# A change to a kernel

A Trainium2 kernel in raw Bass. Each change is traced through the code before it is run; then its result is given, and at the end why.

## The inputs

The reference program's inputs, by name, type and shape:

~~~text
dense_ctx: float32 [2048, 16]
ids: int32 [2048, 40]
tbl_0: float32 [1000, 32]
tbl_1: float32 [12500, 32]
tbl_2: float32 [1250, 32]
tbl_3: float32 [1250, 32]
tbl_4: float32 [12500, 32]
tbl_5: float32 [125000, 32]
tbl_6: float32 [125000, 32]
tbl_7: float32 [125000, 32]
tbl_8: float32 [12500, 32]
tbl_9: float32 [1250, 32]
tbl_10: float32 [1000, 32]
tbl_11: float32 [12500, 32]
tbl_12: float32 [12500, 32]
tbl_13: float32 [12500, 32]
tbl_14: float32 [125000, 32]
tbl_15: float32 [125000, 32]
tbl_16: float32 [1250, 32]
tbl_17: float32 [125000, 32]
tbl_18: float32 [12500, 32]
tbl_19: float32 [12500, 32]
tbl_20: float32 [12500, 32]
tbl_21: float32 [12500, 32]
tbl_22: float32 [1250, 32]
tbl_23: float32 [1250, 32]
tbl_24: float32 [1000, 32]
tbl_25: float32 [12500, 32]
tbl_26: float32 [12500, 32]
tbl_27: float32 [1250, 32]
tbl_28: float32 [1250, 32]
tbl_29: float32 [12500, 32]
tbl_30: float32 [1000, 32]
tbl_31: float32 [12500, 32]
tbl_32: float32 [12500, 32]
tbl_33: float32 [12500, 32]
tbl_34: float32 [1000, 32]
tbl_35: float32 [12500, 32]
tbl_36: float32 [1250, 32]
tbl_37: float32 [1250, 32]
tbl_38: float32 [1000, 32]
tbl_39: float32 [1000, 32]
W_top1: float32 [796, 512]
b_top1: float32 [512]
W_top2: float32 [512, 256]
b_top2: float32 [256]
W_top3: float32 [256, 1]
L0_rec_bilinear_matrices: float32 [780, 32, 32]
~~~

## The kernel

This version passes the check below. Parts that the changes do not touch are left out, as marked.

~~~python
import numpy as np
import concourse.bass as bass
import concourse.mybir as mybir
from contextlib import ExitStack
F32 = mybir.dt.float32
F16 = mybir.dt.float16
BF16 = mybir.dt.bfloat16
I32 = mybir.dt.int32
ALU = mybir.AluOpType
ACT = mybir.ActivationFunctionType
P = 128
FIELDS, DIM = 40, 32
BATCH, DENSE = 2048, 16
H1, H2 = 512, 256
CF = P // DIM
CHUNKS = FIELDS // CF
PAIRS = FIELDS * (FIELDS - 1) // 2
ROWS = [256, 512, 512, 512, 256]
OFF = [sum(ROWS[:o]) for o in range(len(ROWS))]
BLOCKS = len(ROWS)
NB = max(ROWS)
SUBS = NB // P
assert sum(ROWS) == BATCH
CHUNK_OF_STEP = [CHUNKS - 1 - c for c in range(CHUNKS)]
def units_of(a):
    twin = [(a, a)] if a % 2 == 0 else []
    across = [(a, J) for J in range(CHUNKS - 1, a, -1)]
    return across + twin if a else twin + across
UNITS = [u for a in CHUNK_OF_STEP for u in units_of(a)]
NU = len(UNITS)
FIRST_UNIT = {c: UNITS.index(units_of(a)[0]) for c, a in enumerate(CHUNK_OF_STEP) if units_of(a)}
UPT = 8
ZT = (NU + UPT - 1) // UPT
DENSE_SLOT = UPT - 1
assert NU % UPT < UPT and NU % UPT and DENSE == CF * CF
def slot_runs():
    runs = []
    for t in range(ZT):
        ks = range(t * UPT, min(NU, (t + 1) * UPT))
        for a in CHUNK_OF_STEP:
            js = [UNITS[k][1] for k in ks if UNITS[k][0] == a]
            first = min([k for k in ks if UNITS[k][0] == a], default=0) - t * UPT
            if a in js:
                runs.append((t, a, a, a, first))
                js.remove(a)
                first += 1
            if js:
                runs.append((t, a, min(js), max(js), first))
    return runs
RUNS = slot_runs()
SLOT = {(a, J): slot + J - lo for _, a, lo, hi, slot in RUNS for J in range(lo, hi + 1)}
assert len(SLOT) == NU
CYCLES, FIRST_CYCLE = [], []
for _o in range(BLOCKS):
    _k = 0
    FIRST_CYCLE.append(len(CYCLES))
    while _k < NU:
        _ks = [_k]
        while (len(_ks) * ROWS[_o] < NB and _ks[-1] + 1 < NU and (_ks[-1] + 1) % UPT
               and UNITS[_ks[-1] + 1][0] == UNITS[_k][0]):
            _ks.append(_ks[-1] + 1)
        CYCLES.append((_o, _ks))
        _k += len(_ks)
G = len(CYCLES)
FIRST_CYCLE.append(G)
CYCLE_OF = {(o, k): g for g, (o, ks) in enumerate(CYCLES) for k in ks}
def pair(i, j):
    return i * (FIELDS - 1) - i * (i - 1) // 2 + (j - i - 1)
W_WIDTH = [P * len(units_of(a)) for a in CHUNK_OF_STEP]
W_START = [sum(W_WIDTH[:c]) for c in range(CHUNKS)]
W_COLS = sum(W_WIDTH)
def w_col(a, J):
    return W_START[CHUNK_OF_STEP.index(a)] + P * (J - a - (a % 2))
def back_pairs(a):
    return [(CF - 1 - f, CF - 1 - g, pair(CF * (a + 1) + f, CF * (a + 1) + g))
            for f in range(CF) for g in range(f + 1, CF)]
W_LOADS = [0 if a == CHUNKS - 1 else CF + (len(back_pairs(a)) if a % 2 == 0 else 0) for a in CHUNK_OF_STEP]
W1_LOADS = []
for _t, _a, _lo, _hi, _slot in RUNS:
    for _i in range(CF * _a, CF * _a + CF):
        _j = max(CF * _lo, _i + 1)
        if _j < CF * _hi + CF:
            W1_LOADS.append((_t, DIM * (_i - CF * _a) + CF * _slot + _j - CF * _lo, pair(_i, _j), CF * _hi + CF - _j))
    if _lo == _a:
        for _r, _q, _p in back_pairs(_a):
            W1_LOADS.append((_t, DIM * _r + CF * _slot + _q, _p, 1))
for _r in range(CF):
# ... lines 88 to 100 stand in the diff
MISC_AT = {g: [] for g in range(-1, G)}
def depth(job):
    return KC if job[0] == "look" else MLP_DEPTH[job[2]]
def place(jobs, first, last):
    weight = {job: 3 * NB if job[0] == "look" else 4 * ROWS[job[1]] for job in jobs}
    total = sum(weight[job] * depth(job) for job in jobs)
    done = 0
    for job in jobs:
        JOBS.append(job)
        for i in range(depth(job)):
            MISC_AT[first + done * (last - first) // total].append(job + (i,))
# ... lines 112 to 136 stand in the diff
FIRST_TURN = [min(n for n, t in enumerate(TURNS) if t[0] == o) for o in range(BLOCKS)]
TWINS = [(o, a) for o in range(BLOCKS) for a in CHUNK_OF_STEP if a % 2 == 0]
TWIN_CYCLE = [CYCLE_OF[(o, UNITS.index((a, a)))] for o, a in TWINS]
TWIN_AT = {g: [] for g in range(-2, G)}
MIX_AT = {g: [] for g in range(-2, G)}
def turn_cycle(o, J):
    return next((g for g in TURN_AT if (o, CHUNK_OF_STEP.index(J)) in TURN_AT[g]), -2)
for _n, (_o, _a) in enumerate(TWINS):
# ... lines 145 to 150 stand in the diff
    if 0 <= _g + 1 < G:
# ... lines 152 to 163 stand in the diff
            return ctx.enter_context(nc.sbuf_tensor(name, shape, dt))
        def ps(name, shape):
            return ctx.enter_context(nc.psum_tensor(name, shape, F32))
        def sem(name):
            return ctx.enter_context(nc.semaphore(name))
        NL = len(LOOKED)
# ... lines 170 to 183 stand in the diff
        z = sb("z", [P, Z_SLOTS, NB])
        W1 = sb("W1", [P, ZT, H1])
        W2 = sb("W2", [P, H1 // P, H2])
        W3 = sb("W3", [P, H2 // P])
        b1 = sb("b1", [P, H1 // P])
# ... lines 189 to 203 stand in the diff
        select = sb("select", [P, 2 * DIM - CF])
        idx_rows = nc.dram_tensor("idx_rows", (NL, BATCH), F16).ap()
        U = ps("U", [P, 2 * U_SLOTS, NB])
        bank_z = ps("bank_z", [P, NB])
# ... lines 208 to 213 stand in the diff
        hi_split, rest_made, mid_split, mid_rest_made, low_split = (
            sem("hi_split"), sem("rest_made"), sem("mid_split"), sem("mid_rest_made"), sem("low_split"))
# ... lines 216 to 227 stand in the diff
        z_kept, z_read = sem("z_kept"), sem("z_read")
        mlp_full, misc_kept = sem("mlp_full"), sem("misc_kept")
        y_stored = sem("y_stored")
# ... lines 231 to 241 stand in the diff
            o, i = divmod(n, len(RINGED))
            return 2 * (CYCLE_OF[(o, UNITS.index((0, RINGED[i])))] + 1)
# ... lines 244 to 250 stand in the diff
            sp.dma_start(idx[:, 0:ROWS[0] // P, :], tiles[:, 0:ROWS[0] // P, :]).then_inc(ids_loaded, 16)
            def load_W(c):
                a = CHUNK_OF_STEP[c]
                for r in range(CF):
                    i = CF * a + r
                    first = i + 1 if a % 2 == 0 else CF * a + CF
                    at = w_col(a, a) + (r + 1) * DIM if a % 2 == 0 else w_col(a, a + 1)
                    if first < FIELDS:
                        sp.dma_start(W[r * DIM:(r + 1) * DIM, at:W_START[c] + W_WIDTH[c]
                                       ].rearrange("d (j e) -> d j e", e=DIM),
                                     bil[pair(i, first):pair(i, FIELDS - 1) + 1].rearrange("j d e -> d j e")
                                     ).then_inc(W_landed[c], 16)
                for r, q, p in back_pairs(a) if a % 2 == 0 else []:
# ... lines 264 to 274 stand in the diff
                for t in range(ROWS[o] // P):
                    sp.dma_start(dense[:, t, :, CF * DENSE_SLOT:],
                                 dense_ctx[OFF[o] + t * P:OFF[o] + t * P + P, :].rearrange("p (r s) -> p r s", s=CF)
                                 ).then_inc(dense_loaded, 16)
            def store_y(o):
                sp.wait_ge(misc_kept, JOB[("mlp", o, RESULTS - 1)] + 1)
                sp.dma_start(out[OFF[o]:OFF[o] + ROWS[o], :].rearrange("n o -> o n"), y[0:1, 0:ROWS[o]]
                             ).then_inc(y_stored, 16)
            load_tab(sp, 0, 36)
            load_tab(sp, 0, 37)
            sp.wait_ge(stage_zeroed, 1)
            load_tab(sp, 0, 38)
            load_tab(sp, 0, 39)
# ... lines 288 to 321 stand in the diff
        @block.gpsimd
        def _(pool):
            nc.gpsimd.memset(ident[:], 0.0).then_inc(ident_made, 1)
            nc.gpsimd.iota(row_of_i[:], pattern=[[1, KC]], base=0, channel_multiplier=KC).then_inc(row_of_made, 1)
            pool.wait_ge(ident_made, 1)
# ... lines 327 to 340 stand in the diff
                                ap=idx[:, OFF[o] // P + t, field:field + 1], axis=0),
                        ).then_inc(gathered[n % R_SLOTS], 16)
        @block.scalar
# ... lines 344 to 357 stand in the diff
                act.wait_ge(summed, CYCLE_OF[(o, min(NU, t * UPT + UPT) - 1)] + 1)
                at = o * ZT + t
                if at >= Z_SLOTS:
                    earlier, part = divmod(at - Z_SLOTS, ZT)
                    if part < ZT - 1:
                        act.wait_ge(z_read, earlier * (ZT - 1) + part + 1)
                    else:
                        act.wait_ge(mlp_full, earlier * RESULTS + H1 // P)
                nc.scalar.activation(z[:, at % Z_SLOTS, 0:ROWS[o]], bank_z[:, 0:ROWS[o]], ACT.Copy
                                     ).then_inc(z_kept, 1)
            def keep_turn(o, c):
# ... lines 369 to 394 stand in the diff
                    act.wait_ge(multiplied, 2 * (TWIN_CYCLE[n - 1] + 1))
                wait_kept(o, a + 1)
                for r in range(CF):
                    nc.scalar.activation(x_twin[r * DIM:(r + 1) * DIM, 1, 0:N],
                                         x_of(o, a + 1)[(CF - 1 - r) * DIM:(CF - r) * DIM, :], ACT.Copy)
                for r in range(2):
                    nc.scalar.activation(x_twin[r * DIM:(r + 1) * DIM, 0, 0:N],
                                         x_of(o, a + 1)[(CF - 1 - r) * DIM:(CF - r) * DIM, :], ACT.Copy)
            def mix_twin(n):
                (o, a), N = TWINS[n], ROWS[TWINS[n][0]]
                wait_kept(o, a)
                nc.scalar.activation(x_twin[2 * DIM:, 0, 0:N], x_of(o, a)[2 * DIM:, :], ACT.Copy
                                     ).then_inc(twin_copied, 1)
            def keep_mlp(o, j, bank):
                N = ROWS[o]
                act.wait_ge(mlp_full, o * RESULTS + j + 1)
                if j < H1 // P:
                    done = nc.scalar.activation(h1[:, j, 0:N], bank[:, 0:N], ACT.Relu, bias=b1[:, j:j + 1])
                elif j < RESULTS - 1:
                    m = j - H1 // P
                    done = nc.scalar.activation(h2[:, m, 0:N], bank[:, 0:N], ACT.Relu, bias=b2[:, m:m + 1])
                else:
                    if o:
                        act.wait_ge(y_stored, o * 16)
                    done = nc.scalar.activation(y[0:1, 0:N], bank[0:1, 0:N], ACT.Copy)
                done.then_inc(misc_kept, 1)
            act.wait_ge(wide_full, 1)
            nc.scalar.activation(idx_wide[0][:, :, 0:ROWS[0]].rearrange("p (b s) n -> p b s n", s=2),
                                 U[0:KP, 4:6, :].rearrange("p b (s n) -> p b s n", s=2), ACT.Copy
                                 ).then_inc(wide_made, 1)
            split_hi(0)
            split_mid(0)
            act.wait_ge(idx_T_full, 1)
            nc.scalar.activation(idx_T, U[0:NL, 0:BATCH // NB, :].rearrange("p b n -> p (b n)"), ACT.Copy
                                 ).then_inc(idx_T_made, 1)
            act.wait_ge(idx_T_made, 1)
            act.dma_start(idx_rows[:, :], idx_T).then_inc(idx_stored, 16)
            keep_look(0, 0)
            split_hi(1)
            nc.scalar.activation(dense[:].rearrange("p t r d -> p t (r d)"),
                                 ident[:].unsqueeze(1).to_broadcast([P, SUBS, P]), ACT.Copy, scale=0.0)
            nc.scalar.activation(W1[:].rearrange("p t n -> p (t n)").rearrange("p (b n) -> p b n", n=P),
# ... lines 437 to 444 stand in the diff
                        keep_z(o, ks[-1] // UPT)
                if g == G:
                    break
                for kind, o, j, i in MISC_AT.get(g, []):
                    if i == JOB_PARTS[(kind, o, j)] - 1:
                        if kind == "look":
                            keep_look(o, j)
                        else:
                            keep_mlp(o, j, misc)
# ... lines 454 to 459 left out
            for j in range(RESULTS):
                keep_mlp(BLOCKS - 1, j, misc if j == 0 else U[:, j - 1, :])
        @block.vector
        def _(dve):
            nc.vector.memset(stage[0][3 * DIM:, 2:4, :], 0.0)
            nc.vector.memset(stage[1][3 * DIM:, 0:1, :], 0.0).then_inc(stage_zeroed, 1)
            dve.wait_ge(ident_made, 2)
# ... lines 467 to 504 stand in the diff
                N = ROWS[o]
                at = 2 * (U_USE[("half", g, h)] % U_SLOTS)
                to = prod[:, (2 * g + h) % P_SLOTS]
                if 2 * g + h >= P_SLOTS:
                    dve.wait_ge(summed, (2 * g + h - P_SLOTS) // 2 + 1)
                dve.wait_ge(U_made, 2 * g + h + 1)
                Js = [UNITS[k][1] for k in ks]
                m = 0
                while m < len(ks):
                    n = 1
                    if UNITS[ks[m]][0] == Js[m]:
                        if h == 0:
                            nc.vector.tensor_tensor(to[:, 0, m * N:(m + 1) * N], U[:, at, m * N:(m + 1) * N],
                                                    x_of(o, Js[m]), ALU.mult)
                            last = nc.vector.tensor_tensor(to[:, 1, m * N:(m + 1) * N],
                                                           U[:, at + 1, m * N:(m + 1) * N],
                                                           x_twin[:, 0, 0:N], ALU.mult)
                        else:
                            last = nc.vector.tensor_tensor(to[:, :, m * N:(m + 1) * N],
                                                           U[:, at:at + 2, m * N:(m + 1) * N],
                                                           x_twin[:, :, 0:N], ALU.mult)
                    else:
                        while (m + n < len(ks) and UNITS[ks[m + n]][0] != Js[m + n]
                               and Js[m] in RINGED and Js[m + n] in RINGED
# ... lines 529 to 532 left out
                        else:
                            xs = x_of(o, Js[m]).unsqueeze(1)
                        last = nc.vector.tensor_tensor(
                            to[:, :, m * N:(m + n) * N].rearrange("p r (m n) -> p r m n", m=n),
                            U[:, at:at + 2, m * N:(m + n) * N].rearrange("p r (m n) -> p r m n", m=n),
                            xs.unsqueeze(1).to_broadcast([P, 2, n, N]), ALU.mult)
                    m += n
                last.then_inc(multiplied, 1)
            dve.wait_ge(row_of_f_made, 1)
            for k in range(ONES):
# ... lines 543 to 549 stand in the diff
            nc.vector.memset(select[:], 0.0).then_inc(select_zeroed, 1)
            dve.wait_ge(select_zeroed, 1)
            for s in range(CF):
                at = CF * (UPT - 1) + s
                last = nc.vector.memset(select[s * DIM:(s + 1) * DIM, at:at + 1], 1.0)
            last.then_inc(constants, 1)
            for g in range(-1, G):
# ... lines 557 to 582 stand in the diff
                                                start=(k == 0 and part == 0), stop=(k == KC - 1 and part == 2),
                                                skip_group_check=True)
                last.then_inc(ones_used, 1)
            def wait_U(user):
                n = U_USE[user]
                if n >= U_SLOTS:
                    prior = U_USERS[n - U_SLOTS]
                    if prior[0] == "half":
                        pe.wait_ge(multiplied, 2 * prior[1] + prior[2] + 1)
                    else:
                        pe.wait_ge(turn_kept, TURN[prior[1:]] + 1)
                return 2 * (n % U_SLOTS)
            def turn(o, c):
                n = TURN[(o, c)]
# ... lines 597 to 607 stand in the diff
                last.then_inc(turned, 1)
            def project(g):
                o, ks = CYCLES[g]
# ... lines 611 to 621 stand in the diff
                    if UNITS[k] == (a, a):
                        pe.wait_ge(twin_copied, TWINS.index((o, a)) + 1)
                for h in range(2):
                    at = wait_U(("half", g, h))
                    for m, k in enumerate(ks):
                        at_W = w_col(a, UNITS[k][1])
                        for r in (2 * h, 2 * h + 1):
                            row = slice(r * DIM, (r + 1) * DIM)
                            if UNITS[k] != (a, a):
                                last = nc.tensor.matmul(U[:, at + r % 2, m * N:(m + 1) * N], W[row, at_W:at_W + P],
                                                        x_of(o, a)[row, :], start=True, stop=True,
                                                        skip_group_check=True)
                                continue
                            for side in range(2):
                                own = side == 0 and r == 0 or side == 1 and r < CF - 1
                                x = x_of(o, a)[row, :] if own else x_twin[row, 1, 0:N]
                                last = nc.tensor.matmul(U[side * P // 2:(side + 1) * P // 2, at + r % 2,
                                                          m * N:(m + 1) * N],
                                                        W[row, at_W + side * P // 2:at_W + (side + 1) * P // 2], x,
                                                        start=True, stop=True, skip_group_check=True)
                    last.then_inc(U_made, 1)
            def sum_up(g):
                o, ks = CYCLES[g]
                N, t = ROWS[o], ks[0] // UPT
                if ks[0] % UPT == 0 and g:
                    pe.wait_ge(z_kept, o * ZT + t)
                pe.wait_ge(multiplied, 2 * g + 2)
                for m, k in enumerate(ks):
                    slot = SLOT[UNITS[k]]
                    sel = select[:, CF * (UPT - 1 - slot):CF * (UPT - 1 - slot) + DIM]
                    for r in range(CF):
                        last = nc.tensor.matmul(bank_z[r * DIM:(r + 1) * DIM, 0:N], sel,
                                                prod[:, (2 * g + r // 2) % P_SLOTS, r % 2, m * N:(m + 1) * N],
                                                start=(k == t * UPT), stop=(k % UPT == UPT - 1),
                                                skip_group_check=True)
                if ks[-1] == NU - 1:
                    pe.wait_ge(dense_loaded, 16 * sum(ROWS[:o + 1]) // P)
                    for h in range(N // P):
                        for r in range(CF):
                            last = nc.tensor.matmul(bank_z[r * DIM:(r + 1) * DIM, h * P:(h + 1) * P],
                                                    dense[:, h, r, :], ident[:], start=False, stop=True,
                                                    skip_group_check=True)
                last.then_inc(summed, 1)
            def mlp(o, j, t, bank):
                N, depth = ROWS[o], MLP_DEPTH[j]
                if o == 0 and j == 0 and t == 0:
                    pe.wait_ge(mlp_loaded, 16 * MLP_LOADS)
                if j == 0:
                    pe.wait_ge(z_kept, o * ZT + t + 1)
                for q in range(CF if j < RESULTS - 1 else 1):
                    if j < H1 // P:
                        lhs = W1[:, t, j * P + q * DIM:j * P + (q + 1) * DIM]
                        rhs = z[:, (o * ZT + t) % Z_SLOTS, 0:N]
                    elif j < RESULTS - 1:
                        m = j - H1 // P
                        lhs = W2[:, t, m * P + q * DIM:m * P + (q + 1) * DIM]
                        rhs = h1[:, t, 0:N]
                    else:
                        lhs, rhs = W3[:, t:t + 1], h2[:, t, 0:N]
                    res = bank[q * DIM:(q + 1) * DIM, 0:N] if j < RESULTS - 1 else bank[0:1, 0:N]
                    last = nc.tensor.matmul(res, lhs, rhs, start=(t == 0), stop=(t == depth - 1),
                                            skip_group_check=True)
                if t == depth - 1:
                    last.then_inc(mlp_full, 1)
                elif j == H1 // P - 1:
                    last.then_inc(z_read, 1)
            pe.wait_ge(ident_h_made, 1)
            pe.wait_ge(idx_h_made, 1)
            for s in range(CF):
                for t in range(ROWS[0] // P):
                    last = nc.tensor.matmul(U[0:KP, 4 + s // 2, (s % 2 * (ROWS[0] // P) + t) * P:][:, 0:P],
                                            idx_h[:, t, s:s + 1].to_broadcast([P, KP]), ident_h[:],
# ... lines 694 to 700 stand in the diff
            last.then_inc(idx_T_full, 1)
            for k in range(KC):
                look(0, 0, k)
            pe.wait_ge(constants, 1)
            pe.wait_ge(idx_T_made, 1)
            for g in range(-2, G):
                if 0 <= g + 1 < G:
# ... lines 708 to 710 left out
                for kind, o, j, i in MISC_AT.get(g, []):
                    if kind == "look":
                        look(o, j, i)
                    else:
                        if i == 0:
                            pe.wait_ge(misc_kept, JOB[(kind, o, j)])
                        mlp(o, j, i, misc)
                for o, c in TURN_AT[g]:
                    turn(o, c)
            o, n = BLOCKS - 1, JOB[("mlp", BLOCKS - 1, 0)]
            pe.wait_ge(misc_kept, n)
            for t in range(ZT - 1):
                mlp(o, 0, t, misc)
            sum_up(G - 1)
            for j in range(1, H1 // P):
                for t in range(ZT - 1):
                    mlp(o, j, t, U[:, j - 1, :])
            for j in range(H1 // P):
                mlp(o, j, ZT - 1, misc if j == 0 else U[:, j - 1, :])
            for t in range(H1 // P):
                pe.wait_ge(misc_kept, n + t + 1)
                for j in (4, 5):
                    mlp(o, j, t, U[:, j - 1, :])
            for t in range(H2 // P):
                pe.wait_ge(misc_kept, n + 4 + t + 1)
                mlp(o, 6, t, U[:, 5, :])
def kernel(**inputs):
# ... lines 738 to 741 left out
    for name, value in inputs.items():
# ... lines 743 to 745 left out
    out = nc.dram_tensor("out_y", (BATCH, 1), F32, kind="ExternalOutput").ap()
    dlrm_tower(nc, args["dense_ctx"], args["ids"], [args[f"tbl_{f}"] for f in range(FIELDS)], args["W_top1"],
# ... lines 748 to 750 left out
~~~

## The check

Each version is built for the chip and then run in the instruction-level simulator with its race detector on. The run must end, and the outputs must be finite and agree with the reference within bounds. A version can fail by a data race, a semaphore race, a deadlock, NaN or inf, wrong values, a read of memory that it has not written, or a refusal by the build. The simulator fills memory that was never written with NaN and refuses most reads of bytes that still belong to an earlier tile.

## Change 1, to the kernel above

~~~diff
--- before.py
+++ after.py
@@ -88,13 +88,28 @@
     W1_LOADS.append((ZT - 1, DIM * _r + CF * DENSE_SLOT, PAIRS + CF * _r, CF))
 MLP_LOADS = len(W1_LOADS) + 4
 KC, KP = 10, 125
-LOOKED = [36, 37, 38, 39, 0, 2, 3]
-GROUPS = [(9, [36, 37, 38, 39]), (0, [0, 2, 3])]
-VOCAB = {36: 1250, 37: 1250, 38: 1000, 39: 1000, 0: 1000, 2: 1250, 3: 1250}
-GATHERED = [[f for f in range(CF) if CF * a + f not in LOOKED] for a in CHUNK_OF_STEP]
-GROUP_OF_STEP = {CHUNK_OF_STEP.index(a): q for q, (a, _) in enumerate(GROUPS)}
-RINGED = [J for J in CHUNK_OF_STEP if J not in [a for a, _ in GROUPS]]
-LOOK_COL = {(o, J): sum(ROWS[:o]) * len(GROUPS) + ROWS[o] * q for o in range(BLOCKS) for q, (J, _) in enumerate(GROUPS)}
+GROUPS = [[36, 37, 38, 39], [0, 2, 3], [24, 9, 22, 23], [28, 30, 27]]
+LOOKED = [f for fs in GROUPS for f in fs]
+VOCAB = {36: 1250, 37: 1250, 38: 1000, 39: 1000, 0: 1000, 2: 1250, 3: 1250, 24: 1000, 9: 1250, 22: 1250, 23: 1250,
+         28: 1250, 30: 1000, 27: 1250}
+FIRST_LOOK = [0, 0, 1, 1]
+SPLIT_ORDER = [0, 1, 3, 2]
+SPLIT_AT = {1: 1, 3: 4, 2: 7}
+def looks_of(o, J):
+    return [q for q, fs in enumerate(GROUPS) if o >= FIRST_LOOK[q] and any(f // CF == J for f in fs)]
+def gathered_fields(o, a):
+    return [f for f in range(CF) if not any(CF * a + f in GROUPS[q] for q in looks_of(o, a))]
+GATHERED = {(o, c): gathered_fields(o, a) for o in range(BLOCKS) for c, a in enumerate(CHUNK_OF_STEP)}
+def pieces(fields):
+    found = []
+    for f in fields:
+        J, q = f // CF, f % CF
+        if found and found[-1][0] == J and found[-1][2] == q and found[-1][1] != 1:
+            found[-1] = (J, found[-1][1], q + 1)
+        else:
+            found.append((J, q, q + 1))
+    return found
+RINGED = CHUNK_OF_STEP[1:-1]
 MLP_DEPTH = [ZT] * (H1 // P) + [H1 // P] * (H2 // P) + [H2 // P]
 RESULTS = len(MLP_DEPTH)
 JOBS = [("look", 0, 0)]
@@ -112,25 +127,23 @@
             done += weight[job]
 def mlp_jobs(o, js=range(RESULTS)):
     return [("mlp", o, j) for j in js]
-place([("look", o, q) for o, q in ((1, 0), (0, 1), (2, 0), (1, 1), (3, 0))], 0, FIRST_CYCLE[1])
-place(mlp_jobs(0, (0, 1)) + [("look", 2, 1)] + mlp_jobs(0, (2, 3)) + [("look", 4, 0)] + mlp_jobs(0, (4, 5))
-      + [("look", 3, 1)] + mlp_jobs(0, (6,)) + [("look", 4, 1)], FIRST_CYCLE[1], FIRST_CYCLE[2] - 1)
-for _o in range(2, BLOCKS):
-    place(mlp_jobs(_o - 1), FIRST_CYCLE[_o], FIRST_CYCLE[_o + 1] - 1)
+place([("look", 0, 1), ("look", 1, 0), ("look", 1, 3), ("look", 1, 2)], 0, FIRST_CYCLE[1])
+for _o in range(1, BLOCKS):
+    _mlp, _next = mlp_jobs(_o - 1), _o + 1 < BLOCKS
+    place(_mlp[:2] + [("look", _o, 1)] + _mlp[2:4] + [("look", _o + 1, 0)] * _next + _mlp[4:]
+          + [("look", _o + 1, 3), ("look", _o + 1, 2)] * _next, FIRST_CYCLE[_o], FIRST_CYCLE[_o + 1] - 1)
 for _j in range(RESULTS):
     JOBS.append(("mlp", BLOCKS - 1, _j))
 JOB = {job: n for n, job in enumerate(JOBS)}
 JOB_PARTS = {job: depth(job) for job in JOBS}
 LOOK_ORDER = [job[1:] for job in JOBS if job[0] == "look"]
 LOOK_PART = {(o, q, k): n * KC + k for n, (o, q) in enumerate(LOOK_ORDER) for k in range(KC)}
-assert len(LOOK_ORDER) == len(GROUPS) * BLOCKS
-WIDE_ORDER = [[o for o, g in LOOK_ORDER if g == q] for q in range(len(GROUPS))]
-assert all(w == list(range(BLOCKS)) for w in WIDE_ORDER)
-TABS_SPLIT_AT = 1
+assert all(LOOK_ORDER.index((o, q)) >= 0 for q in range(len(GROUPS)) for o in range(FIRST_LOOK[q], BLOCKS))
+SPLIT = {q: n for n, q in enumerate(SPLIT_ORDER)}
 TURN_AT = {g: [] for g in range(-2, G)}
 for _o in range(BLOCKS):
     for _c in range(CHUNKS):
-        if GATHERED[_c]:
+        if GATHERED[(_o, _c)]:
             TURN_AT[max(-2, CYCLE_OF[(_o, FIRST_UNIT[_c])] - (3 if _o else 2))].append((_o, _c))
 TURNS = [t for g in range(-2, G) for t in TURN_AT[g]]
 TURN = {t: n for n, t in enumerate(TURNS)}
@@ -145,6 +158,7 @@
     _mix = max(turn_cycle(_o, _a), TWIN_CYCLE[_n] - 3)
     MIX_AT[_mix].append(_n)
     TWIN_AT[min(_mix, max(turn_cycle(_o, _a + 1), TWIN_CYCLE[_n - 1] + 1 if _n else -2))].append(_n)
+BURST, PAUSE = 8, 3
 U_SLOTS = 3
 U_USERS = []
 for _g in range(-2, G):
@@ -152,12 +166,12 @@
         U_USERS += [("half", _g + 1, 0), ("half", _g + 1, 1)]
     U_USERS += [("turn",) + t for t in TURN_AT[_g]]
 U_USE = {user: n for n, user in enumerate(U_USERS)}
-X_SLOTS, R_SLOTS, P_SLOTS, Z_SLOTS, ONES = 10, 12, 6, 10, 4
-assert all(sum(m[0] == "look" for m in ms) <= ONES // 2 for ms in MISC_AT.values())
+X_SLOTS, R_SLOTS, P_SLOTS, Z_SLOTS, ONES = 10, 8, 6, 10, 4
+assert all(sum(m[0] == "look" for m in ms) < ONES for ms in MISC_AT.values())
 def x_slot(o, J):
     return (o * len(RINGED) + RINGED.index(J)) % X_SLOTS
 def turned_with(slot, n):
-    return sum((ROWS[o] // P) * len(GATHERED[c]) for o, c in TURNS[:n + 1] if TURN[(o, c)] % R_SLOTS == slot)
+    return sum((ROWS[o] // P) * len(GATHERED[(o, c)]) for o, c in TURNS[:n + 1] if TURN[(o, c)] % R_SLOTS == slot)
 def dlrm_tower(nc, dense_ctx, ids, tables, W_top1, b_top1, W_top2, b_top2, W_top3, bil, out):
     with ExitStack() as ctx:
         def sb(name, shape, dt=F32):
@@ -170,14 +184,14 @@
         idx = sb("idx", [P, BATCH // P, FIELDS], I32)
         idx_h = sb("idx_h", [P, BATCH // P, NL], F16)
         ident_h = sb("ident_h", [P, P], F16)
-        idx_wide = [sb(f"idx_wide{q}", [KP, len(fs), NB], F16) for q, (_, fs) in enumerate(GROUPS)]
+        idx_wide = [sb(f"idx_wide{n}", [KP, CF, NB], F16) for n in range(2)]
         row_of = sb("row_of", [P, KC])
         row_of_i = sb("row_of_i", [P, KC], I32)
         tabs = sb("tabs", [P, NL, 3, KC * DIM], BF16)
         ones = sb("ones", [KP, ONES, CF, NB], BF16)
         rows = sb("rows", [P, R_SLOTS, SUBS, CF, DIM])
         x_T = sb("x_T", [P, X_SLOTS, NB])
-        x_look = sb("x_look", [P, BATCH * len(GROUPS)])
+        x_look = sb("x_look", [P, 3, NB])
         x_twin = sb("x_twin", [P, 2, NB])
         W = sb("W", [P, W_COLS])
         prod = sb("prod", [P, P_SLOTS, 2, NB])
@@ -189,15 +203,14 @@
         b2 = sb("b2", [P, H2 // P])
         h1 = sb("h1", [P, H1 // P, NB])
         h2 = sb("h2", [P, H2 // P, NB])
-        y = sb("y", [1, NB])
+        y = sb("y", [P, NB])
         prods = prod[:].rearrange("p s r n -> p (s r n)")
         spare_z = z[:, ZT:, :].rearrange("p s n -> p (s n)")
-        spare_h = h2[:].rearrange("p m n -> p (m n)")
-        T0, T1 = (len(fs) * KC * DIM for _, fs in GROUPS)
-        stage = [prods[:, 0:T0].rearrange("p (f n) -> p f n", n=KC * DIM),
-                 spare_z[:, 0:T1].rearrange("p (f n) -> p f n", n=KC * DIM)]
-        rest = [prods[:, T0:2 * T0].rearrange("p (f n) -> p f n", n=KC * DIM),
-                spare_h[:, 0:T1].rearrange("p (f n) -> p f n", n=KC * DIM)]
+        spare_h, spare_h1, spare_W = (t[:].rearrange("p m n -> p (m n)") for t in (h2, h1, W2))
+        TABS = [len(fs) * KC * DIM for fs in GROUPS]
+        stage = [prods[:, 0:TABS[0]], spare_z[:, 0:TABS[1]], spare_h1[:, 0:TABS[2]], spare_W[:, 0:TABS[3]]]
+        rest = [prods[:, TABS[0]:2 * TABS[0]], spare_h[:, 0:TABS[1]], spare_z[:, 0:TABS[2]], spare_h[:, 0:TABS[3]]]
+        stage, rest = ([t.rearrange("p (f n) -> p f n", n=KC * DIM) for t in ts] for ts in (stage, rest))
         idx_T = h1[:].rearrange("p m n -> p (m n)")[0:NL, :].bitcast(F16)[:, 0:BATCH]
         dense = sb("dense", [P, SUBS, CF, DIM])
         ident = sb("ident", [P, P])
@@ -208,6 +221,7 @@
         misc = ps("misc", [P, NB])
         ids_loaded, ids_rest_loaded = sem("ids_loaded"), sem("ids_rest_loaded")
         W_zeroed, stage_zeroed, W1_zeroed = sem("W_zeroed"), sem("stage_zeroed"), sem("W1_zeroed")
+        late_stage_zeroed = sem("late_stage_zeroed")
         select_zeroed, constants = sem("select_zeroed"), sem("constants")
         ident_made, row_of_made = sem("ident_made"), sem("row_of_made")
         tabs_landed = [sem(f"tabs_landed{q}") for q in range(len(GROUPS))]
@@ -216,12 +230,12 @@
         idx_h_made, idx_h_rest_made, idx_T_full, idx_T_made = sem("idx_h_made"), sem("idx_h_rest_made"), sem("idx_T_full"), sem("idx_T_made")
         ident_h_made, wide_full, wide_made = sem("ident_h_made"), sem("wide_full"), sem("wide_made")
         idx_stored = sem("idx_stored")
-        wide_landed = [sem(f"wide_landed{q}") for q in range(len(GROUPS))]
+        wide_landed = [sem(f"wide_landed{n}") for n in range(2)]
         row_of_f_made = sem("row_of_f_made")
         ones_made, ones_used = sem("ones_made"), sem("ones_used")
         gathered = [sem(f"gathered{s}") for s in range(R_SLOTS)]
         turned, turn_kept = sem("turned"), sem("turn_kept")
-        twin_copied = sem("twin_copied")
+        twin_copied, paused = sem("twin_copied"), sem("paused")
         W_landed = [sem(f"W_landed{c}") for c in range(CHUNKS)]
         mlp_loaded = sem("mlp_loaded")
         U_made, multiplied, summed = sem("U_made"), sem("multiplied"), sem("summed")
@@ -231,11 +245,11 @@
         dense_loaded = sem("dense_loaded")
         block = ctx.enter_context(nc.Block())
         def load_tab(queue, q, f):
-            queue.dma_start(stage[q][0:VOCAB[f] // KC, GROUPS[q][1].index(f), :],
+            queue.dma_start(stage[q][0:VOCAB[f] // KC, GROUPS[q].index(f), :],
                             tables[f].rearrange("(p k) d -> p (k d)", k=KC)).then_inc(tabs_landed[q], 16)
         def group_cols(q):
-            at = LOOKED.index(GROUPS[q][1][0])
-            return slice(at, at + len(GROUPS[q][1]))
+            at = LOOKED.index(GROUPS[q][0])
+            return slice(at, at + len(GROUPS[q]))
         def tab_cols(h):
             return slice(h * KC // 2 * DIM, (h + 1) * KC // 2 * DIM)
         def last_use(n):
@@ -244,7 +258,14 @@
         def x_of(o, J):
             if J in RINGED:
                 return x_T[:, x_slot(o, J), 0:ROWS[o]]
-            return x_look[:, LOOK_COL[(o, J)]:LOOK_COL[(o, J)] + ROWS[o]]
+            return x_look[:, o % 2 if J else 2, 0:ROWS[o]]
+        def free_of(o, J):
+            if J in RINGED:
+                n = o * len(RINGED) + RINGED.index(J) - X_SLOTS
+                return last_use(n) if n >= 0 else 0
+            if J == 0:
+                return 2 * FIRST_CYCLE[o]
+            return 2 * (CYCLE_OF[(o - 2, UNITS.index((0, J)))] + 1) if o > 1 else 0
         @block.sync
         def _(sp):
             tiles = ids.rearrange("(t p) f -> p t f", p=P)
@@ -264,11 +285,12 @@
                     at = w_col(a, a) + q * DIM
                     sp.dma_start(W[r * DIM:(r + 1) * DIM, at:at + DIM], bil[p]).then_inc(W_landed[c], 16)
             def load_wide(o, q):
-                if o:
-                    sp.wait_ge(ones_made, (LOOK_ORDER.index((o - 1, q)) + 1) * KC)
-                sp.dma_start(idx_wide[q][:, :, 0:ROWS[o]],
+                n = LOOK_ORDER.index((o, q))
+                if n > 1:
+                    sp.wait_ge(ones_made, (n - 1) * KC)
+                sp.dma_start(idx_wide[n % 2][:, 0:len(GROUPS[q]), 0:ROWS[o]],
                              idx_rows[group_cols(q), OFF[o]:OFF[o] + ROWS[o]].partition_broadcast(KP)
-                             ).then_inc(wide_landed[q], 16)
+                             ).then_inc(wide_landed[n % 2], 16)
             def load_dense(o):
                 if o:
                     sp.wait_ge(summed, FIRST_CYCLE[o])
@@ -288,34 +310,40 @@
             sp.dma_start(idx[:, ROWS[0] // P:, :], tiles[:, ROWS[0] // P:, :]).then_inc(ids_rest_loaded, 16)
             sp.wait_ge(W_zeroed, 1)
             load_W(1)
-            for f in GROUPS[1][1]:
+            for f in GROUPS[1]:
                 load_tab(sp, 1, f)
             load_W(2)
             sp.wait_ge(idx_stored, 16)
+            load_wide(0, 1)
             load_wide(1, 0)
-            load_wide(0, 1)
             load_W(3)
             load_W(4)
+            sp.wait_ge(late_stage_zeroed, 1)
+            for q in (3, 2):
+                for f in GROUPS[q]:
+                    load_tab(sp, q, f)
             sp.wait_ge(W1_zeroed, 1)
             load_dense(0)
-            load_wide(2, 0)
             for c in range(5, CHUNKS):
                 load_W(c)
-            load_wide(1, 1)
-            load_wide(3, 0)
-            for t, row, at, m in W1_LOADS:
+            load_wide(1, 3)
+            for t, row, at, m in W1_LOADS[:len(W1_LOADS) // 2]:
                 sp.dma_start(W1[row:row + m, t, :], W_top1[at:at + m, :]).then_inc(mlp_loaded, 16)
+            load_wide(1, 2)
+            for t, row, at, m in W1_LOADS[len(W1_LOADS) // 2:]:
+                sp.dma_start(W1[row:row + m, t, :], W_top1[at:at + m, :]).then_inc(mlp_loaded, 16)
+            sp.wait_ge(rest_made, 2 * SPLIT[3] + 2)
             sp.dma_start(W2[:], W_top2.rearrange("(m p) n -> p m n", p=P)).then_inc(mlp_loaded, 16)
             with nc.allow_non_contiguous_dma(reason="biases and output column, a few values"):
                 sp.dma_start(W3[:], W_top3.rearrange("(m p) o -> p (m o)", p=P)).then_inc(mlp_loaded, 16)
                 sp.dma_start(b1[:], b_top1.rearrange("(m p) -> p m", p=P)).then_inc(mlp_loaded, 16)
                 sp.dma_start(b2[:], b_top2.rearrange("(m p) -> p m", p=P)).then_inc(mlp_loaded, 16)
-            load_wide(2, 1)
-            load_wide(4, 0)
-            load_wide(3, 1)
-            load_wide(4, 1)
             for o in range(1, BLOCKS):
+                load_wide(o, 1)
                 load_dense(o)
+                if o + 1 < BLOCKS:
+                    for q in (0, 3, 2):
+                        load_wide(o + 1, q)
                 store_y(o - 1)
             store_y(BLOCKS - 1)
             sp.wait_ge(y_stored, 16 * BLOCKS)
@@ -327,14 +355,27 @@
             nc.gpsimd.affine_select(out=ident[:], in_=ident[:], compare_op=ALU.not_equal, fill=1.0, base=0,
                                     pattern=[[-1, P]], channel_multiplier=1).then_inc(ident_made, 1)
             pool.wait_ge(ids_loaded, 16)
+            pool.wait_ge(ident_made, 2)
+            begun = pauses = 0
             for n, (o, c) in enumerate(TURNS):
                 if n >= R_SLOTS:
                     pool.wait_ge(turned, n - R_SLOTS + 1)
-                for f in GATHERED[c]:
+                left = ROWS[o] // P * len(GATHERED[(o, c)]) - 1
+                for f in GATHERED[(o, c)]:
                     field = CF * CHUNK_OF_STEP[c] + f
-                    if n == FIRST_TURN[1] and f == GATHERED[c][0]:
+                    if n == FIRST_TURN[1] and f == GATHERED[(o, c)][0]:
                         pool.wait_ge(ids_rest_loaded, 16)
                     for t in range(ROWS[o] // P):
+                        if begun and begun % BURST == 0:
+                            pool.wait_ge(gathered[slot], landed)
+                            for _ in range(PAUSE):
+                                if pauses:
+                                    pool.wait_ge(paused, pauses)
+                                nc.gpsimd.memset(y[DIM:2 * DIM, :], 0.0).then_inc(paused, 1)
+                                pauses += 1
+                        begun += 1
+                        slot, landed = n % R_SLOTS, 16 * (turned_with(n % R_SLOTS, n) - left)
+                        left -= 1
                         nc.gpsimd.indirect_dma_start(
                             out=rows[:, n % R_SLOTS, t, f, :], out_offset=None, in_=tables[field][:, :],
                             in_offset=bass.IndirectOffsetOnAxis(
@@ -344,14 +385,14 @@
         def _(act):
             def split_hi(q):
                 fs = group_cols(q)
-                act.wait_ge(tabs_landed[q], 16 * len(GROUPS[q][1]))
+                act.wait_ge(tabs_landed[q], 16 * len(GROUPS[q]))
                 for h in range(2):
                     nc.scalar.activation(tabs[0:KP, fs, 0, tab_cols(h)], stage[q][0:KP, :, tab_cols(h)], ACT.Copy
                                          ).then_inc(hi_split, 1)
             def split_mid(q):
                 fs = group_cols(q)
                 for h in range(2):
-                    act.wait_ge(rest_made, 2 * q + h + 1)
+                    act.wait_ge(rest_made, 2 * SPLIT[q] + h + 1)
                     nc.scalar.activation(tabs[0:KP, fs, 1, tab_cols(h)], rest[q][0:KP, :, tab_cols(h)], ACT.Copy
                                          ).then_inc(mid_split, 1)
             def keep_z(o, t):
@@ -369,26 +410,27 @@
                 n, N = TURN[(o, c)], ROWS[o]
                 at = 2 * (U_USE[("turn", o, c)] % U_SLOTS)
                 J = CHUNK_OF_STEP[c]
-                if J in RINGED and o * len(RINGED) + RINGED.index(J) >= X_SLOTS:
-                    act.wait_ge(multiplied, last_use(o * len(RINGED) + RINGED.index(J) - X_SLOTS))
+                if free_of(o, J):
+                    act.wait_ge(multiplied, free_of(o, J))
                 act.wait_ge(turned, n + 1)
-                lo, hi = DIM * GATHERED[c][0], DIM * GATHERED[c][-1] + DIM
-                nc.scalar.activation(x_of(o, J)[lo:hi, :], U[lo:hi, at, 0:N], ACT.Copy).then_inc(turn_kept, 1)
+                for _, lo, hi in pieces([CF * J + f for f in GATHERED[(o, c)]]):
+                    last = nc.scalar.activation(x_of(o, J)[lo * DIM:hi * DIM, :], U[lo * DIM:hi * DIM, at, 0:N],
+                                                ACT.Copy)
+                last.then_inc(turn_kept, 1)
             def keep_look(o, q):
-                N, (J, fs) = ROWS[o], GROUPS[q]
                 act.wait_ge(ones_used, LOOK_PART[(o, q, KC - 1)] + 1)
-                if q == 1:
-                    nc.scalar.activation(x_of(o, J)[0:DIM, :], misc[0:DIM, 0:N], ACT.Copy)
-                    last = nc.scalar.activation(x_of(o, J)[2 * DIM:, :], misc[2 * DIM:, 0:N], ACT.Copy)
-                else:
-                    last = nc.scalar.activation(x_of(o, J), misc[:, 0:N], ACT.Copy)
+                for J, lo, hi in pieces(GROUPS[q]):
+                    if free_of(o, J):
+                        act.wait_ge(multiplied, free_of(o, J))
+                    last = nc.scalar.activation(x_of(o, J)[lo * DIM:hi * DIM, :], misc[lo * DIM:hi * DIM, 0:ROWS[o]],
+                                                ACT.Copy)
                 last.then_inc(misc_kept, 1)
             def wait_kept(o, J):
                 c = CHUNK_OF_STEP.index(J)
-                if GATHERED[c]:
+                if GATHERED[(o, c)]:
                     act.wait_ge(turn_kept, TURN[(o, c)] + 1)
-                if c in GROUP_OF_STEP:
-                    act.wait_ge(misc_kept, JOB[("look", o, GROUP_OF_STEP[c])] + 1)
+                for q in looks_of(o, J):
+                    act.wait_ge(misc_kept, JOB[("look", o, q)] + 1)
             def copy_twin(n):
                 (o, a), N = TWINS[n], ROWS[TWINS[n][0]]
                 if n:
@@ -437,8 +479,11 @@
                                  ident[:].unsqueeze(1).to_broadcast([P, ZT * H1 // P, P]), ACT.Copy, scale=0.0
                                  ).then_inc(W1_zeroed, 1)
             for g in range(-2, G + 1):
-                if g == TABS_SPLIT_AT + 1:
-                    split_mid(1)
+                for q, at in SPLIT_AT.items():
+                    if g == at - 1 and q > 1:
+                        split_hi(q)
+                    if g == at + 1:
+                        split_mid(q)
                 if g >= 1:
                     o, ks = CYCLES[g - 1]
                     if ks[-1] % UPT == UPT - 1 or ks[-1] == NU - 1:
@@ -467,38 +512,42 @@
             nc.vector.tensor_copy(ident_h[:], ident[:]).then_inc(ident_h_made, 1)
             dve.wait_ge(row_of_made, 1)
             nc.vector.tensor_copy(row_of[:], row_of_i[:]).then_inc(row_of_f_made, 1)
-            def to_half(t0, t1):
-                nc.vector.tensor_copy(idx_h[:, t0:t1, 0:4], idx[:, t0:t1, 36:40])
-                nc.vector.tensor_copy(idx_h[:, t0:t1, 4:5], idx[:, t0:t1, 0:1])
-                return nc.vector.tensor_copy(idx_h[:, t0:t1, 5:7], idx[:, t0:t1, 2:4])
+            beside = [(LOOKED.index(f), f, n) for f, n in ((36, 4), (0, 1), (2, 2), (24, 1), (9, 1), (22, 2), (28, 1),
+                                                           (30, 1), (27, 1))]
+            def to_half(t0, t1, runs):
+                for at, f, n in runs:
+                    last = nc.vector.tensor_copy(idx_h[:, t0:t1, at:at + n], idx[:, t0:t1, f:f + n])
+                return last
             dve.wait_ge(ids_loaded, 16)
-            to_half(0, ROWS[0] // P).then_inc(idx_h_made, 1)
+            to_half(0, ROWS[0] // P, beside[:1]).then_inc(idx_h_made, 1)
             for a in range(0, CHUNKS, 2):
                 zero = nc.vector.memset(W[:, w_col(a, a):w_col(a, a) + P], 0.0)
             zero.then_inc(W_zeroed, 1)
+            nc.vector.memset(stage[2][3 * DIM:, 0:1, :], 0.0)
+            nc.vector.memset(stage[3][3 * DIM:, 1:2, :], 0.0).then_inc(late_stage_zeroed, 1)
             def split_rest(q):
                 fs = group_cols(q)
                 for h in range(2):
-                    dve.wait_ge(hi_split, 2 * q + h + 1)
+                    dve.wait_ge(hi_split, 2 * SPLIT[q] + h + 1)
                     nc.vector.tensor_tensor(rest[q][0:KP, :, tab_cols(h)], stage[q][0:KP, :, tab_cols(h)],
                                             tabs[0:KP, fs, 0, tab_cols(h)], ALU.subtract).then_inc(rest_made, 1)
             def split_low(q):
                 fs = group_cols(q)
                 for h in range(2):
-                    dve.wait_ge(mid_split, 2 * q + h + 1)
+                    dve.wait_ge(mid_split, 2 * SPLIT[q] + h + 1)
                     nc.vector.tensor_tensor(tabs[0:KP, fs, 2, tab_cols(h)], rest[q][0:KP, :, tab_cols(h)],
                                             tabs[0:KP, fs, 1, tab_cols(h)], ALU.subtract).then_inc(low_split, 1)
             def one_hot(o, q, k):
-                N, fs = ROWS[o], GROUPS[q][1]
-                n = LOOK_PART[(o, q, k)]
+                N, fs = ROWS[o], GROUPS[q]
+                n, job = LOOK_PART[(o, q, k)], LOOK_ORDER.index((o, q))
                 if k == 0:
-                    if o == 0 and q == 0:
+                    if job == 0:
                         dve.wait_ge(wide_made, 1)
                     else:
-                        dve.wait_ge(wide_landed[q], 16 * (o + q))
+                        dve.wait_ge(wide_landed[job % 2], 16 * ((job + 1) // 2))
                 if n >= ONES:
                     dve.wait_ge(ones_used, n - ONES + 1)
-                nc.vector.tensor_scalar(ones[:, n % ONES, 0:len(fs), 0:N], idx_wide[q][:, :, 0:N],
+                nc.vector.tensor_scalar(ones[:, n % ONES, 0:len(fs), 0:N], idx_wide[job % 2][:, 0:len(fs), 0:N],
                                         row_of[0:KP, k:k + 1], None, ALU.is_equal).then_inc(ones_made, 1)
             def multiply(g, h):
                 o, ks = CYCLES[g]
@@ -543,7 +592,8 @@
                 one_hot(0, 0, k)
             split_rest(0)
             dve.wait_ge(ids_rest_loaded, 16)
-            to_half(ROWS[0] // P, BATCH // P).then_inc(idx_h_rest_made, 1)
+            to_half(ROWS[0] // P, BATCH // P, beside[:1])
+            to_half(0, BATCH // P, beside[1:]).then_inc(idx_h_rest_made, 1)
             split_low(0)
             for k in range(ONES, KC):
                 one_hot(0, 0, k)
@@ -557,26 +607,27 @@
                 if g >= 0:
                     multiply(g, 0)
                     multiply(g, 1)
-                if g == TABS_SPLIT_AT:
-                    split_rest(1)
-                if g == TABS_SPLIT_AT + 1:
-                    split_low(1)
+                for q, at in SPLIT_AT.items():
+                    if g == at:
+                        split_rest(q)
+                    if g == at + 1:
+                        split_low(q)
                 for kind, o, q, k in MISC_AT.get(g + 1, []):
                     if kind == "look":
                         one_hot(o, q, k)
         @block.tensor
         def _(pe):
             def look(o, q, k):
-                N, (J, fs) = ROWS[o], GROUPS[q]
+                N, fs = ROWS[o], GROUPS[q]
                 n, job = LOOK_PART[(o, q, k)], JOB[("look", o, q)]
                 if k == 0 and job:
                     pe.wait_ge(misc_kept, job)
-                if o == 0 and k % (KC // 2) == 0:
-                    pe.wait_ge(low_split, 2 * q + k // (KC // 2) + 1)
+                if o == FIRST_LOOK[q] and k % (KC // 2) == 0:
+                    pe.wait_ge(low_split, 2 * SPLIT[q] + k // (KC // 2) + 1)
                 pe.wait_ge(ones_made, n + 1)
                 for part in range(3):
                     for s, field in enumerate(fs):
-                        f = field - CF * J
+                        f = field % CF
                         last = nc.tensor.matmul(misc[f * DIM:(f + 1) * DIM, 0:N],
                                                 tabs[0:KP, LOOKED.index(field), part, k * DIM:(k + 1) * DIM],
                                                 ones[:, n % ONES, s, 0:N],
@@ -597,11 +648,11 @@
                 at = wait_U(("turn", o, c))
                 pe.wait_ge(gathered[n % R_SLOTS], 16 * turned_with(n % R_SLOTS, n))
                 for t in range(ROWS[o] // P):
-                    if len(GATHERED[c]) == CF:
+                    if len(GATHERED[(o, c)]) == CF:
                         last = nc.tensor.transpose(U[:, at, t * P:(t + 1) * P],
                                                    rows[:, n % R_SLOTS, t].rearrange("p f d -> p (f d)"), ident[:])
                     else:
-                        for f in GATHERED[c]:
+                        for f in GATHERED[(o, c)]:
                             last = nc.tensor.matmul(U[f * DIM:(f + 1) * DIM, at, t * P:(t + 1) * P],
                                                     rows[:, n % R_SLOTS, t, f, :], ident[:], start=True, stop=True,
                                                     skip_group_check=True)
@@ -611,11 +662,11 @@
                 N, a = ROWS[o], UNITS[ks[0]][0]
                 c = CHUNK_OF_STEP.index(a)
                 if ks[0] == FIRST_UNIT[c]:
-                    if GATHERED[c]:
+                    if GATHERED[(o, c)]:
                         pe.wait_ge(turn_kept, TURN[(o, c)] + 1)
-                    looked = 0 if c == 1 else c
-                    if looked in GROUP_OF_STEP:
-                        pe.wait_ge(misc_kept, JOB[("look", o, GROUP_OF_STEP[looked])] + 1)
+                    for J in [a, CHUNKS - 1] if c == 1 else [a]:
+                        for q in looks_of(o, J):
+                            pe.wait_ge(misc_kept, JOB[("look", o, q)] + 1)
                     if o == 0:
                         pe.wait_ge(W_landed[c], 16 * W_LOADS[c])
                 for k in ks:
@@ -694,7 +745,7 @@
                                             start=True, stop=True, skip_group_check=True)
             last.then_inc(wide_full, 1)
             for t in range(BATCH // P):
-                if t == ROWS[0] // P:
+                if t == 0:
                     pe.wait_ge(idx_h_rest_made, 1)
                 last = nc.tensor.matmul(U[0:NL, t // SUBS, t % SUBS * P:(t % SUBS + 1) * P], idx_h[:, t, :], ident_h[:],
                                         start=True, stop=True, skip_group_check=True)
~~~

### Trace

**Step 1. The diff in order.**
- GROUPS grows from 2 to 4. LOOKED has 14 fields. FIRST_LOOK, SPLIT_ORDER, SPLIT_AT, `looks_of`, per-block GATHERED and `pieces` are new.
- `place` receives a new job order, so MISC_AT, JOB and LOOK_ORDER change. TURN_AT follows the new GATHERED.
- BURST/PAUSE appear and R_SLOTS goes from 12 to 8. `idx_wide` becomes two shared buffers, `x_look` becomes 3 slots, and `y` becomes [128, 512].
- `stage`/`rest` of groups 2 and 3 lie in h1, W2, spare_z and h2. `late_stage_zeroed` and `paused` are new semaphores.
- `free_of` is new and gates `keep_turn` and `keep_look`.
- The sync queue has new load orders. Pool has pauses. ACT and DVE have splits at new cycles. `to_half` uses runs. PE has new waits in `look` and `project`.

**Step 2. Sizes.** Bytes per partition:
- idx 2560, idx_h 448, ident_h 256, idx_wide 8192, row_of pair 80: 11536.
- tabs 26880, ones 16384, rows 16384: 71184.
- x_T 20480, x_look 6144, x_twin 4096, W 25600: 127504.
- prod 24576, z 20480, W1 14336, W2 4096, W3 and biases 32: 191024.
- h1 8192, h2 4096, y 2048, dense 2048, ident 512, select 240: 208160.

The Trainium skill's SBUF page gives about 208 KiB usable, so about 4,600 bytes remain and the space holds.

**Step 3. Do the borrowed stages fit, and are they free?** TABS = [1280, 960, 1280, 960] floats. h1 has 2048, W2 1024, h2 1024. spare_z has 3*512 = 1536, since NU = 50 and ZT = 7. All fit. idx_T occupies h1 on partitions 0:14, and its DMA is awaited by `sp.wait_ge(idx_stored, 16)` before the group 2 loads. W2's real load waits for `rest_made` 2*2+2 = 6, after group 3's residue is made. rest[2] reuses stage[1], whose last DVE read is at g=1, while rest[2] is first written at g=7. Closed.

**Step 4. idx_wide sharing.** LOOK_ORDER starts (0,0), (0,1), (1,0), (1,3), (1,2), (1,1). Job 1 waits landed[1] at 16, job 2 landed[0] at 16, job 3 landed[1] at 32, job 4 landed[0] at 32. `load_wide` waits `ones_made >= (n-1)*KC`, so job n-2 has been consumed. The counts match.

**Step 5. idx_h.** The runs fill columns 0-3, 4, 5-6, 7, 8, 9-10, 11, 12, 13, which is all 14. PE waits `idx_h_rest_made` at t == 0. The late `to_half` follows `split_rest(0)`, which needs hi_split, which ACT gives after `wide_full`; the early PE reads are therefore over.

**Step 6. Partition ranges.** `pieces` keeps a range starting at quadrant 1 to one quadrant. Group 2 gives (6,0,1), (2,1,2), (5,2,4). Group 3 gives (7,0,1), (7,2,3), (6,3,4). The gathered remainder of chunk 6 is (6,1,2), (6,2,3). These cover each chunk once, and every start is 0/32/64/96.

**Step 7. Pool pauses.** `landed` for the first gather of a turn is 16*(prior+1) and reaches the full count at the last. Each pause waits only for DMAs already issued and for Pool's own earlier memsets. The memset touches y partitions 32:64, while ACT and the store use 0:1. No conflict.

**Step 8. Cycle numbers of block 0.** UNITS runs by a: 8 holds k0-1, 7 k2-3, 6 k4-7, 5 k8-11, 4 k12-17, 3 k18-23, 2 k24-31, 1 k32-39, 0 k40-49. For a=0 the order is the twin k40, (0,9) k41, (0,8) k42, (0,7) k43, on to (0,1) k49. With 256 rows each cycle holds two units, so k40,41 are cycle 20, k42,43 cycle 21, and FIRST_CYCLE[1] = 25.

**Step 9. Where the looks fall.** `place([("look", 0, 1), ("look", 1, 0), ("look", 1, 3), ("look", 1, 2)], 0, FIRST_CYCLE[1])` spreads 40 equal parts, and part i goes to i*25//40. (0,1) runs from cycle 0 to 5 and (1,0) ends at 19*25//40 = 11. Look (1,3) has parts 20-29, and its last is 725//40 = 18. Look (1,2) starts with part 30, at 750//40 = 18. So MISC_AT[18] ends with (look,1,3,9) and then (look,1,2,0).

**Step 10. When may `keep_look(1, 3)` write?** It runs in ACT's iteration 18. The pieces for chunk 7 give n = 8+1-10 = -1, so no wait. The piece (6,3,4) gives RINGED.index(6) = 2 and n = 8+2-10 = 0, so `return last_use(n) if n >= 0` calls last_use(0). That is `2 * (CYCLE_OF[(0, UNITS.index((0, 8)))] + 1)` = 2*22 = 44. ACT therefore stands at `act.wait_ge(multiplied, free_of(o, J))` until both halves of multiply(21) are done.

**Step 11. Can multiply(21) be reached with ACT held?** multiply(21) waits `U_made` 43 and 44, from project(21). PE projects g+1 in iteration g, so it must pass iterations 18 and 19 first. In iteration 18, after project(19), PE runs `look(1, 3, 9)` and then `look(1, 2, 0)`. There `if k == 0 and job: pe.wait_ge(misc_kept, job)` has job = JOB[("look",1,2)] = 4. misc_kept is then 3, from (0,0), (0,1) and (1,0). The fourth increment is `last.then_inc(misc_kept, 1)` of keep_look(1,3), behind the wait for 44.

PE has projected at most cycle 19, so multiplied can reach 40 at most. ACT needs 44, PE needs ACT's increment, and DVE needs PE.

**Step 12. Could the left-out ACT lines break this ring?** Lines 454 to 459 follow the MISC loop of the same iteration, so they come after the blocked instruction in ACT's stream. Nothing else increments multiplied, and misc_kept is otherwise incremented only by `keep_mlp`, later in ACT's stream. Even without PE's wait, turn (0, step 9) is in TURN_AT[20-2 = 18], and project(20) needs its turn_kept. The ring is closed on every schedule.

**Step 13. Remaining places.** For splits, hi_split order 0,1,3,2 agrees with SPLIT. ACT does hi(3) at g=3 and mid(3) at g=5, while DVE does rest at 4 and low at 5. Group 2 uses 6, 8, 7, 8. These advance. `keep_look(1,0)` at g=11 writes x_look slot 1 with free_of 0, so it passes. Look (1,2) would also wait for cycles 21 and 23, but it is never reached.

**Step 14. Weighing.** No earlier race, unwritten read or illegal operand was found in the printed lines, and the space holds. The hang is certain: ACT waits for multiplied 44 in its iteration 18 while PE waits for misc_kept 4 in its own. The forecast is a deadlock in block 0.

Verdict before the run: it deadlocks (chance of passing: 4 in 100).

### Result

The version deadlocked.

~~~text
DeadlockException: Deadlock detected!
simulate(): machine quiescent with 15 timeline(s) still parked — deadlock:
  Core 0: PE waits for DVE, DVE waits for PE.
  Core 0: PE is stuck at I-4623 (EventSemaphore, just before kernel.py:631): low_split (Sem118) is 2 and must be >= 3. DVE I-2810 (TensorTensor, kernel.py:538) would add 1, but comes 5 instructions after I-2802, where DVE is stuck; 5 more instructions would add to
~~~

## Trying a fix

PE stands before kernel.py:631 with `low_split` 2, needing 3. That is `2 * SPLIT[q] + k // (KC // 2) + 1` for q = 1, k = 0: look (0,1,0), which the new `place` list puts in cycle 0. Group 1's low parts come in DVE iteration 2, after multiply(2), which needs project(2) from PE's iteration 1; its mid parts come at the top of ACT's iteration 2. Step 9 placed this look but missed the wait. DVE's I-2802 is likely in multiply(2); the message is cut before naming its wait. Steps 10 and 11 found a second ring behind it: keep_look(1,3) in iteration 18 needs `multiplied` 44. A repair must start (0,1) once its split is reachable and end (1,3) and (1,2) once multiply(21) and multiply(23) are reachable. The placement does both without touching a wait.

~~~diff
--- before.py
+++ after.py
@@ -128,5 +128,7 @@
 def mlp_jobs(o, js=range(RESULTS)):
     return [("mlp", o, j) for j in js]
-place([("look", 0, 1), ("look", 1, 0), ("look", 1, 3), ("look", 1, 2)], 0, FIRST_CYCLE[1])
+place([("look", 0, 1), ("look", 1, 0)], 3, 16)
+place([("look", 1, 3)], 16, 22)
+place([("look", 1, 2)], 22, 26)
 for _o in range(1, BLOCKS):
     _mlp, _next = mlp_jobs(_o - 1), _o + 1 < BLOCKS
~~~

Look (0,1) now runs in cycles 3 to 8, (1,0) ends in 15, (1,3) in 21 and (1,2) in 25. Their keeps need `multiplied` 44 and 48, given by cycles 21 and 23. No cycle holds more than three look parts, so the assert on `ONES` holds, and job order and buffer parity stay. Look (2,3) ends in 65 and needs cycle 67, whose projection precedes look (2,2,0), so it should pass. Unprinted ACT lines and never-reached code remain the risk. Chance of passing: 76 in 100.

The patched version passed the check.

The run confirms that the placement ends the hang; the patched version was not run on a chip. It cures both rings, but no run tested the cure of the masked one alone. "DVE's I-2802 is likely in multiply(2)" is false: one_hot(0,1,4) stops DVE an iteration earlier. "A repair must" end the looks late is too strong, since more x_T slots would also serve. The start in cycle 0 and one even spread are given up.

## Why change 1 failed

The deciding rule is in the code: each engine's stream reaches its waits in program order. DVE stops even before the multiply: one_hot(0,1,4), at g=1, has n = 14 and needs `ones_used` 11, which PE's stuck part would give. In the original kernel five jobs shared the span and (0,1) came second, at 10*25//50 = 5, after the split. A chip would hang too.

The trace in hindsight. Right outcome by a wrong cause. Step 9 had the deciding number, "(0,1) runs from cycle 0 to 5", but never compared it with the split at g=2.

Step 13 is false: of the splits it says "These advance", having tested groups 3 and 2 only. Its "so it passes" for g=11 is false too, as PE stops in iteration 0. Step 14's forecast names iteration 18, never reached.

The ring of steps 10 to 12 recounts correctly but was masked, and no run showed it. The patched version lacks it, as (1,3) ends in cycle 21 and (1,2) in 25.

To carry over. When a change reorders jobs placed over cycles, compare each job's first cycle with the cycle in which its tables are prepared, for every group, and check that the preparing engine needs nothing that comes after the waiting job. Do this from the first job on, before following later rings.
